# A change to a kernel

A Trainium2 kernel in raw Bass. Each change is traced through the code before it is run; then its result is given, and at the end why.

## The inputs

From the reference program:

~~~python
kernel_name = 'mk_cond_resid_d1_seqx_r2_73e926'
_drawn_inputs = setup_inputs
def setup_inputs(seed: int=0):
    np.random.seed(seed)
    _w = jnp.asarray
    def _rec_inputs():
        import jax
        import jax.numpy as jnp
        _rk = jax.random.key(seed)
        x = 0.0001044 + 1 * jax.random.normal(jax.random.fold_in(_rk, 1), (16, 512, 512), jnp.float32)
        _lenS = 512 - jax.random.randint(jax.random.fold_in(_rk, 7), (16,), 0, max(1, 512 // 4) + 1, jnp.int32)
        _lenS2 = 512 - jax.random.randint(jax.random.fold_in(_rk, 8), (16,), 0, max(1, 512 // 4) + 1, jnp.int32)
        cond_1024 = 0.00141218 + 0.997886 * jax.random.normal(jax.random.fold_in(_rk, 11), (16, 512), jnp.float32)
        return (x, cond_1024)
    x, cond_1024 = _rec_inputs()
    def _L0_cond_setup():
        import jax, jax.numpy as jnp
        import numpy as np
        B, T, C = (64, 256, 512)
        key = jax.random.key(seed)
        ks = jax.random.split(key, 17)
        s_in = 1.0 / np.sqrt(C)
        def lin(kw, kb, fan_in):
            s = 1.0 / np.sqrt(fan_in)
            W = jax.random.uniform(kw, (C, fan_in), jnp.float32, -s, s)
            b = jax.random.uniform(kb, (C,), jnp.float32, -s, s)
            return (W, b)
        Wxz, bxz = lin(ks[0], ks[1], C)
        Whz, bhz = lin(ks[2], ks[3], C)
        Wxr, bxr = lin(ks[4], ks[5], C)
        Whr, bhr = lin(ks[6], ks[7], C)
        Wxh, bxh = lin(ks[8], ks[9], C)
        Whh, bhh = lin(ks[10], ks[11], C)
        Whq, bhq = lin(ks[12], ks[13], C)
        X = jax.random.normal(ks[14], (B, T, C), jnp.float32)
        h0 = jax.random.normal(ks[15], (B, C), jnp.float32)
        return {'X': X, 'h0': h0, 'Wxz': Wxz, 'bxz': bxz, 'Whz': Whz, 'bhz': bhz, 'Wxr': Wxr, 'bxr': bxr, 'Whr': Whr, 'bhr': bhr, 'Wxh': Wxh, 'bxh': bxh, 'Whh': Whh, 'bhh': bhh, 'Whq': Whq, 'bhq': bhq}
    _L0_cond_all = _L0_cond_setup()
    _L0_cond_in = {k: v for k, v in _L0_cond_all.items() if k in ('Wxz', 'bxz', 'Whz', 'bhz', 'Wxr', 'bxr', 'Whr', 'bhr', 'Wxh', 'bxh', 'Whh', 'bhh', 'Whq', 'bhq')}
    del _L0_cond_all
    return {'x': x, 'cond_1024': cond_1024, 'L0_cond_Wxz': _L0_cond_in['Wxz'], 'L0_cond_bxz': _L0_cond_in['bxz'], 'L0_cond_Whz': _L0_cond_in['Whz'], 'L0_cond_bhz': _L0_cond_in['bhz'], 'L0_cond_Wxr': _L0_cond_in['Wxr'], 'L0_cond_bxr': _L0_cond_in['bxr'], 'L0_cond_Whr': _L0_cond_in['Whr'], 'L0_cond_bhr': _L0_cond_in['bhr'], 'L0_cond_Wxh': _L0_cond_in['Wxh'], 'L0_cond_bxh': _L0_cond_in['bxh'], 'L0_cond_Whh': _L0_cond_in['Whh'], 'L0_cond_bhh': _L0_cond_in['bhh'], 'L0_cond_Whq': _L0_cond_in['Whq'], 'L0_cond_bhq': _L0_cond_in['bhq']}
def setup_inputs(seed=0):
    import zlib
    import numpy as np
    out = dict(_drawn_inputs(seed))
    spreads = {}
    factors = {'cond_1024': 3.353,
     'L0_cond_bxz': 22.801,
     'L0_cond_Whz': 4.098,
     'L0_cond_bhz': 24.378,
     'L0_cond_Wxr': 8.0,
     'L0_cond_bxr': 200.0,
     'L0_cond_Whr': 8.0,
     'L0_cond_bhr': 200.0,
     'L0_cond_bxh': 4.701,
     'L0_cond_bhh': 4.614}
    for name, (base, spread) in spreads.items():
        noise = np.random.default_rng([zlib.crc32(name.encode()), seed]).standard_normal(out[name].shape)
        drawn = base * np.exp(spread * noise) if base else spread * noise
        out[name] = jnp.asarray(drawn.astype(out[name].dtype))
    for name, factor in factors.items():
        out[name] = (out[name] * factor).astype(out[name].dtype)
    return out
~~~

## The kernel

This version passes the check below. Parts that the changes do not touch are left out, as marked.

~~~python
from contextlib import ExitStack
import concourse.bass as bass
from concourse import mybir
F32 = mybir.dt.float32
ALU = mybir.AluOpType
ACT = mybir.ActivationFunctionType
PE = mybir.EngineType.PE
P = 128
G = 4
Q = 32
B = 16
C = G * P
R, Z, H = range(3)
PARTS = [(0, 1), (1, 2), (2, 4)]
N = len(PARTS)
BLOCK = 96
HALF = 2 * BLOCK
COLS = 2 * HALF
X_OF = {1: 4, 2: 5, 3: 3, 4: 6, 5: 0, 6: 1, 7: 2}
W_OF = {1: 4, 2: 5, 3: 6, 4: 3, 5: 0, 6: 1, 7: 2}
X_RAW = {(0, 0): 0, (0, 1): 1, (1, 1): 2, (1, 0): 3}
W_RAW = {(0, 0): 0, (1, 0): 1, (1, 1): 2, (0, 1): 3}
FIRST, SECOND = (1, 2, 4), (5, 6, 7, 3)
PLACE = {b: n for n, b in enumerate(FIRST + SECOND)}
V0, V1, U1, T1, T2, T3, T4 = 4, 5, 6, 0, 1, 2, 3
def gru(nc, x_t, x_res, h0, w_x, w_h, w_q, b_gate, b_out, out):
# ... lines 27 to 29 left out
    YW = P // 2
    with ExitStack() as ctx:
        def sb(name, shape):
            return ctx.enter_context(nc.sbuf_tensor(name, shape, F32))
        def bank(name):
            return ctx.enter_context(nc.psum_tensor(name, [P, 512], F32))
        def sem(name):
            return ctx.enter_context(nc.semaphore(name))
        w_all = sb("w_all", [P, 8, 2 * G * HALF])
        w_sub = sb("w_sub", [P, 4, 7, G * BLOCK])
        wh = [sb(f"wh{g}", [P, G, C]) for g in range(3)]
        wq = sb("wq", [P, G, C])
        bias_in = sb("bias_in", [2, G, 512])
        ones = sb("ones", [2, Q])
# ... lines 44 to 71 left out
        pre_t = [sb(f"pre_t{g}", [P, G, Q]) for g in range(3)]
        r_gate = sb("r_gate", [P, G, B])
        z_gate = sb("z_gate", [P, G, B])
        u_bank = [bank("u_bank0"), bank("u_bank1")]
        v_bank = bank("v_bank")
        y_bank = bank("y_bank")
        a_bank = bank("a_bank")
        b_bank = bank("b_bank")
        c_bank = bank("c_bank")
        d_bank = bank("d_bank")
# ... lines 82 to 85 left out
        wh_loaded = [sem(f"wh_loaded{g}") for g in range(3)]
        wq_loaded = sem("wq_loaded")
# ... lines 88 to 101 left out
        x_loaded = sem("x_loaded")
        s_ready = {n: sem(f"s{n}_ready") for n in range(1, 5)}
        x_sub_made = sem("x_sub_made")
        p1a_done, p2a_done, p3a_done, p4a_done, p5a_done, p6a_done, p7a_done = (
            sem(f"p{a}a_done") for a in range(1, 8))
        p1d_done, p2d_done, p3d_done, p4d_done, p5d_done, p6d_done, p7d_done = (
            sem(f"p{a}d_done") for a in range(1, 8))
        a_started, d_started = sem("a_started"), sem("d_started")
# ... lines 110 to 118 left out
        u_put = [sem("u_put0"), sem("u_put1")]
        v_put = [sem("v_put0"), sem("v_put1")]
# ... lines 121 to 123 left out
        yt_ready = [sem(f"yt{n}_ready") for n in range(1, 5)]
# ... lines 125 to 150 left out
        state_ready = [sem(f"state_ready{h}") for h in range(N)]
        block = ctx.enter_context(nc.Block())
        Q16_AT, Q5_AT, Q7_AT, Y_AT = 0, YW, 2 * YW, (3 * YW, 3 * YW + P)
        RH = 2 * P
        def flat(t):
            return t.rearrange("p m b -> p (m b)")
        def gate_rows(g, par, rows):
            if g == Z:
                return v_bank[rows, P * par:P * (par + 1)]
            at = 0 if g == R else P
            return u_bank[par][rows, at:at + P]
        def gate_part(g, par, a, b):
            if g == Z:
                return v_bank[:, P * par + Q * a:P * par + Q * b]
            at = 0 if g == R else P
            return u_bank[par][:, at + Q * a:at + Q * b]
        def state_before(c):
            par, s = divmod(c, 2)
            return states[:, 1 - par, :, 2 * B:3 * B] if s == 0 else states[:, par, :, B:2 * B]
        def w_block(slot, j, l):
            return w_all[:, slot].rearrange("p (j t l c) -> p j t l c", j=2, t=G, l=2)[:, j, :, l, :]
        def w_summed(n, slot):
            return w_sub[:, n - 1, slot].rearrange("p (t c) -> p t c", t=G)
        def turn_loop(eng, turn):
            turn(0)
            turn(1)
            with eng.Fori(2, turns - 2) as n:
                turn(n)
            turn(turns - 2, begins=False)
            turn(turns - 1, ends=False, begins=False)
        @block.sync
        def _(sp):
            def load_x(k):
                sp.dma_start(x_all[:, 4:8], x_t[k + 2]).then_inc(x_loaded, 16)
            def load_res(k, par):
                sp.dma_start(y_io[:, par], x_res[k]).then_inc(y_loaded[par], 16)
            def store(k, par):
                sp.wait_ge(y_added, k + 1)
                sp.dma_start(out[k], y_io[:, par]).then_inc(stored[par], 16)
            def turn(n, ends=True, begins=True):
                first = isinstance(n, int) and n == 0
                for odd in range(2):
                    i = 2 * n + odd
                    if odd == 0 and begins and not first:
                        sp.wait_ge(x_sub_made, 4 * n)
                        sp.wait_ge(p4a_done, n)
                        load_x(n)
                    if not first:
                        for par in range(2):
                            sp.wait_ge(stored[par], 16 * (i - 1))
                            load_res(2 * i - 2 + par, par)
                    if not first or odd == 1:
                        for par in range(2):
                            store(2 * i - 2 + par, par)
            sp.dma_start(x_plain[:, 0, 0:2], x_t[0][:, 0:2]).then_inc(x_first_loaded, 16)
            sp.dma_start(w_all[:, 4:6], w_x[:, 0:2]).then_inc(wx_loaded[0], 16)
            sp.dma_start(h0_in[:], h0).then_inc(h0_loaded, 16)
            sp.dma_start(w_all[:, 6:8], w_x[:, 2:4]).then_inc(wx_loaded[1], 16)
            sp.dma_start(x_plain[:, 0, 2:4], x_t[0][:, 2:4]).then_inc(x_second_loaded, 16)
            for g in range(3):
                sp.dma_start(wh[g][:], w_h[g]).then_inc(wh_loaded[g], 16)
            sp.dma_start(x_plain[:, 1], x_t[1]).then_inc(x_rest_loaded, 16)
            load_x(0)
            sp.wait_ge(wh_loaded[Z], 16)
            sp.dma_start(wq[:], w_q).then_inc(wq_loaded, 16)
            sp.dma_start(bias_out[:], b_out).then_inc(bias_out_loaded, 16)
            load_res(0, 0)
            load_res(1, 1)
            turn_loop(sp, turn)
            for par in range(2):
                sp.wait_ge(stored[par], 16 * (2 * turns - 1))
                load_res(pairs - 2 + par, par)
            for par in range(2):
                store(pairs - 2 + par, par)
            for par in range(2):
                sp.wait_ge(stored[par], 32 * turns)
        @block.gpsimd
        def _(pool):
            def output_biases():
                pool.wait_ge(bias_out_loaded, 16)
                nc.gpsimd.tensor_copy(bias_q[:, 0:YW], bias_out[:, 0:YW])
                nc.gpsimd.tensor_tensor(bias_q[:, YW:2 * YW], bias_out[:, YW:P], bias_out[:, 0:YW], ALU.subtract)
                nc.gpsimd.memset(bias_q[:, 2 * YW:3 * YW], 0.0).then_inc(bias_q_ready, 1)
            def x_sum(n, k):
                x00, x01, x11, x10 = (x_all[:, 4 + m] for m in range(4))
                s = {m: x_all[:, m - 1] for m in range(1, 5)}
                if n == 1:
                    pool.wait_ge(x_loaded, 16 * (k + 1))
                    nc.gpsimd.tensor_tensor(s[1], x10, x11, ALU.add).then_inc(s_ready[1], 1)
                elif n == 2:
                    pool.wait_ge(s_ready[1], k + 1)
                    nc.gpsimd.tensor_tensor(s[2], s[1], x00, ALU.subtract).then_inc(s_ready[2], 1)
                elif n == 4:
                    pool.wait_ge(s_ready[2], k + 1)
                    nc.gpsimd.tensor_tensor(s[4], x01, s[2], ALU.subtract).then_inc(s_ready[4], 1)
                else:
                    nc.gpsimd.tensor_tensor(s[3], x00, x10, ALU.subtract).then_inc(s_ready[3], 1)
# ... lines 248 to 265 left out
            def combine(op, made, z, x, k):
                pool.wait_ge(made, 7 * k + op - 1) if op > 1 or not isinstance(k, int) or k > 0 else None
                of = {1: (x(0, 0), z(1), z(2)), 2: (z(6), z(1), z(6)), 3: (z(3), z(5), z(3)),
                      4: (x(0, 1), z(6), z(3)), 5: (z(7), z(6), z(7)), 6: (x(1, 0), z(7), z(4)),
                      7: (x(1, 1), z(7), z(5))}[op]
                nc.gpsimd.tensor_tensor(*of, ALU.add).then_inc(made, 1)
            def part(i, l, row=None, cols=None):
                at = HALF * cols + BLOCK * l
                if row is None:
                    return x_parts[:].rearrange("p (a i) c -> p a i c", a=2)[:, :, i, at:at + BLOCK]
                return x_parts[:, 2 * row + i, at:at + BLOCK]
            def combine_11(op, k):
                if op == 1:
                    pool.wait_ge(z11a_out, k + 1)
                    wait_put(v_put[0], 2 * (k + 1))
                elif op == 2:
                    pool.wait_ge(z11d_out, k + 1)
                elif op == 6:
                    wait_put(v_put[1], 2 * (k + 1))
                combine(op, made_11, lambda b: z_of[:, 0, PLACE[b]], lambda i, l: part(i, l, 0, 0), k)
            def combine_21(op, k):
                if op == 1:
                    pool.wait_ge(z21a_out, k + 1)
                    wait_put(v_put[0], 2 * (k + 1) + 1)
                elif op == 2:
                    pool.wait_ge(z21d_out, k + 1)
                elif op == 6:
                    wait_put(v_put[1], 2 * (k + 1) + 1)
                combine(op, made_21, lambda b: z_of[:, 2, PLACE[b]], lambda i, l: part(i, l, 1, 0), k)
# ... lines 295 to 306 left out
            def wait_put(put, count):
                pool.wait_ge(put, count)
            def after_state(t):
                pool.wait_ge(state_ready[N - 1], t + 1)
            def after_sums(i):
                pool.wait_ge(ys4_ready, i + 1)
            def after_reset(t):
                pool.wait_ge(reset_ready[N - 1], t + 1)
            def after_kept(t):
                pool.wait_ge(kept_ready, t + 1)
            def w_t3(m):
                at = slice(m * G * BLOCK, (m + 1) * G * BLOCK)
                nc.gpsimd.tensor_tensor(w_all[:, T3, at], w_all[:, U1, at], w_all[:, 7, at], ALU.subtract
                                        ).then_inc(t_ready[T3], 1)
            def w_sub3(slot):
                if slot in t_ready:
                    pool.wait_ge(t_ready[slot], 4 if slot == T3 else 2 if slot == T4 else 1)
                nc.gpsimd.tensor_tensor(w_summed(3, slot), w_block(slot, 1, 1), w_block(slot, 0, 1), ALU.subtract
                                        ).then_inc(w_sub3_made, 1)
# ... lines 326 to 445 left out
        def _(pe):
            def x_products(to, a, blocks, only=None):
                x, w = X_OF[a], W_OF[a]
                x_raw = x_all[:, x].rearrange("p (i j q) -> p i j q", i=2, j=2)
                for at, b in enumerate(blocks):
                    if only is not None and at not in only:
                        continue
                    of = {1: x_raw[:, 0, 0], 2: x_raw[:, 0, 1], 4: x_raw[:, 1, 1], 3: x_sub[:, 3, x],
                          5: x_sub[:, 0, x], 6: x_sub[:, 1, x], 7: x_sub[:, 2, x]}[b]
                    by = {1: lambda: w_block(w, 0, 0), 2: lambda: w_block(w, 1, 0), 3: lambda: w_block(w, 1, 1),
                          4: lambda: w_summed(4, w), 5: lambda: w_summed(1, w), 6: lambda: w_summed(2, w),
                          7: lambda: w_summed(3, w)}[b]()
                    for j in range(G):
                        mm = nc.tensor.matmul(to[Q * j:Q * (j + 1), BLOCK * at:BLOCK * (at + 1)], of, by[:, j, :],
                                              start=False, stop=True, skip_group_check=True)
                return mm
            def plain(q, to, cols, width):
                n, p = divmod(q, 4)
                row, i = divmod(p, 2)
                for m in range(G):
                    k, j = divmod(m, 2)
                    x = x_plain[:, n, X_RAW[row, k]].rearrange("p (i j q) -> p i j q", i=2, j=2)[:, i, j]
                    w = [w_all[:, 4 + W_RAW[k, l]].rearrange("p (j t c) -> p j t c", j=2, t=G)[:, j] for l in range(2)]
                    for t in range(G):
                        rows = slice(Q * t, Q * (t + 1))
                        for l in range(2):
                            lo, hi = max(cols, HALF * l), min(cols + width, HALF * (l + 1))
                            if lo < hi:
                                mm = nc.tensor.matmul(to(rows, lo, hi), x, w[l][:, t, lo - HALF * l:hi - HALF * l],
                                                      start=False, stop=(m == G - 1), skip_group_check=True)
                return mm
            def plain_to_gates(q):
                par = q % 2
                plain(q, lambda rows, lo, hi: u_bank[par][rows, lo:hi], 0, RH)
                plain(q, lambda rows, lo, hi: v_bank[rows, P * par + lo - RH:P * par + hi - RH], RH, P)
            def plain_to(q, to):
                plain(q, lambda rows, lo, hi: to[rows, lo:hi], 0, COLS).then_inc(plain_done, 1)
            def y_product(at, of, w):
                for m in range(half):
                    for j in range(G):
                        mm = nc.tensor.matmul(y_bank[Q * j:Q * (j + 1), at:at + YW], of(m), w(m, j), start=False,
                                              stop=(m == half - 1), skip_group_check=True)
                return mm
            def state(par, part):
                return lambda m: states[:, par, part * half + m, B:3 * B]
            def state_sum(n):
                return lambda m: h_sum[n][:, m, :]
            def wq_part(part, col):
                return lambda m, j: wq[:, part * half + m, P * j + col:P * j + col + YW]
            def wq_of(n):
                return lambda m, j: wq_sum[n - 1][:, m, YW * j:YW * (j + 1)]
            def q1():
                y_product(Q16_AT, state(0, 0), wq_part(0, 0)).then_inc(q1_done, 1)
            def q2():
                y_product(Y_AT[0], state(0, 1), wq_part(1, 0)).then_inc(q2_done, 1)
            def q3():
                y_product(Y_AT[0] + YW, state_sum(4), wq_part(1, YW)).then_inc(q34_done, 1)
            def q4():
                y_product(Y_AT[1], state(1, 1), wq_of(4))
            def q5():
                y_product(Q5_AT, state_sum(1), wq_of(1)).then_inc(q57_done, 1)
            def q6():
                y_product(Q16_AT, state_sum(2), wq_of(2)).then_inc(q6_done, 1)
            def q7():
                y_product(Q7_AT, state_sum(3), wq_of(3))
            def project_y(par):
                to, at = ((a_bank, 0), (y_bank, Y_AT[1]))[par]
                for m in range(G):
                    for h, (a, _) in enumerate(PARTS):
                        if m == a:
                            pe.wait_ge(state_ready[h], 2 * pairs - 1 + 2 * par)
                    for j in range(G):
                        mm = nc.tensor.matmul(to[Q * j:Q * (j + 1), at:at + P],
                                              states[:, par, m, B:3 * B], wq[:, m, P * j:P * (j + 1)], start=False,
                                              stop=(m == G - 1), skip_group_check=True)
                return mm
            def recur(g, t, c):
                par, s = divmod(c, 2)
                if isinstance(t, int) and t == 0:
                    pe.wait_ge(wh_loaded[g], 16)
                for m in range(G):
                    for h, (a, _) in enumerate(PARTS):
                        if m == a and g == R:
                            pe.wait_ge(state_ready[h], t + 1)
                        if m == a and g == H:
                            pe.wait_ge(reset_ready[h], t + 1)
                    if g == H:
                        of = reset_state[:, m, B:2 * B] if s == 0 else reset_state[:, m, :]
                    else:
                        of = state_before(c)[:, m] if s == 0 else states[:, par, m, 0:2 * B]
                    rows = B if s == 0 else 2 * B
                    for j in range(G):
                        mm = nc.tensor.matmul(gate_rows(g, par, slice(Q * j, Q * j + rows)), of,
                                              wh[g][:, m, P * j:P * (j + 1)], start=False,
                                              stop=(m == G - 1), skip_group_check=True)
                mm.then_inc(pre_done[g], 1)
            def half_turn(i, t, x_gap, first=False, end=False):
                for c in range(4):
                    par, s = divmod(c, 2)
                    if s == 0 and not (first and par == 0):
                        if first:
                            pass
                        else:
                            pe.wait_ge(u_put[par], i)
                    recur(R, t + c, c)
                    if first and c == 0:
                        plain_to(2, a_bank)
                    if s == 0 and not first:
                        pe.wait_ge(v_put[par], i)
                    recur(Z, t + c, c)
                    if first and c == 0:
                        plain_to(3, b_bank)
                    if c == 0:
                        pe.wait_ge(ys2_ready, i + 1)
                        q6()
                    elif c == 1:
                        pe.wait_ge(q16_copied, i + 1)
                        q7()
                    elif c == 2:
                        if end:
                            pe.wait_ge(yv_b_put, i)
                        else:
                            pe.wait_ge(q_filled, i + 1)
                        q4()
                    elif not end:
                        pe.wait_ge(yv_a_put, i + 1)
                        q2()
                    recur(H, t + c, c)
                    x_gap(c)
                    if c == 1:
                        pe.wait_ge(yt_ready[0], 2)
                        q5()
                    elif c == 2:
                        pe.wait_ge(ys4_ready, i + 1)
                        pe.wait_ge(wq_loaded, 16)
                        q3()
                        if not end:
                            q1()
                    elif c == 3 and end:
                        pe.wait_ge(y_filled, 2)
                        project_y(0).then_inc(y_projected, 1)
            def plain_gap(c):
                if c == 0:
                    pe.wait_ge(x_rest_loaded, 16)
                elif c >= 2:
                    pe.wait_ge(bank_ready, c - 1)
                plain_to(4 + c, (c_bank, d_bank, a_bank, b_bank)[c])
            def batch_begins(c, n):
                if c == 0:
                    pe.wait_ge(a_started, n + 1)
                    pe.wait_ge(x_loaded, 16 * (n + 1))
                    pe.wait_ge(w_sub_made, 3)
                    x_products(a_bank, 1, FIRST).then_inc(p1a_done, 1)
                elif c == 1:
                    pe.wait_ge(b_put_a, n + 1)
                    pe.wait_ge(s_ready[2], n + 1)
                    pe.wait_ge(w_sub_made, 9)
                    x_products(a_bank, 6, FIRST).then_inc(p6a_done, 1)
                    x_products(b_bank, 2, FIRST).then_inc(p2a_done, 1)
                elif c == 2:
                    pe.wait_ge(c_put_a, n + 1)
                    pe.wait_ge(s_ready[3], n + 1)
                    pe.wait_ge(s_ready[4], n + 1)
                    pe.wait_ge(w_sub_made, 15)
                    x_products(a_bank, 7, FIRST).then_inc(p7a_done, 1)
                    x_products(c_bank, 3, FIRST, (0, 1))
                else:
                    x_products(c_bank, 3, FIRST, (2,)).then_inc(p3a_done, 1)
                    pe.wait_ge(b_started_a, n + 1)
                    pe.wait_ge(w_sub_made, 18)
                    x_products(b_bank, 5, FIRST).then_inc(p5a_done, 1)
                    pe.wait_ge(d_started, n + 1)
                    pe.wait_ge(x_sub_made, 4 * n + 4)
                    pe.wait_ge(w_sub3_made, 1)
                    x_products(d_bank, 1, SECOND).then_inc(p1d_done, 1)
            def batch_goes_on(c, n):
                if c == 0:
                    pe.wait_ge(z22a_out, n + 1)
                    x_products(a_bank, 4, FIRST).then_inc(p4a_done, 1)
                    pe.wait_ge(b_put_d, n + 1)
                    pe.wait_ge(w_sub3_made, 5)
                    x_products(d_bank, 6, SECOND).then_inc(p6d_done, 1)
                elif c == 1:
                    x_products(b_bank, 2, SECOND).then_inc(p2d_done, 1)
                    pe.wait_ge(c_put_d, n + 1)
                    x_products(d_bank, 7, SECOND, (0,))
                elif c == 2:
                    x_products(d_bank, 7, SECOND, (1, 2, 3)).then_inc(p7d_done, 1)
                    x_products(c_bank, 3, SECOND, (0,))
                else:
                    x_products(c_bank, 3, SECOND, (1, 2, 3)).then_inc(p3d_done, 1)
                    pe.wait_ge(b_started_d, n + 1)
                    pe.wait_ge(w_sub3_made, 6)
                    x_products(b_bank, 5, SECOND).then_inc(p5d_done, 1)
            def batch_ends(n):
                pe.wait_ge(z22d_out, n)
                pe.wait_ge(w_sub3_made, 7)
                x_products(d_bank, 4, SECOND).then_inc(p4d_done, 1)
            def batch_gap(c, n, later):
                with pe.If(later):
                    batch_goes_on(c, n)
                with pe.Else():
                    if c == 0:
                        with pe.If(n):
                            batch_ends(n)
                    batch_begins(c, n)
            def last_gap(c, n):
                if c == 0:
                    batch_ends(n)
            pe.wait_ge(zeros_ready, 1)
            for j in range(G):
                nc.tensor.matmul(y_bank[Q * j:Q * (j + 1), :], zeros[:, 0:Q], zeros[:], start=True, stop=True)
            pe.wait_ge(ones_ready, 1)
            pe.wait_ge(bias_loaded, 16)
            for to, at, cols in ((b_bank, 0, COLS), (u_bank[0], 0, RH), (v_bank, RH, RH), (u_bank[1], 0, RH),
                                 (a_bank, 0, COLS), (c_bank, 0, COLS), (d_bank, 0, COLS)):
                for j in range(G):
                    mm = nc.tensor.matmul(to[Q * j:Q * (j + 1), 0:cols], ones[:], bias_in[:, j, at:at + cols],
                                          start=True, stop=True)
                if to is b_bank:
                    mm.then_inc(biases_in, 1)
            pe.wait_ge(x_first_loaded, 16)
            pe.wait_ge(wx_loaded[0], 16)
# ... lines 669 to 683 left out
        def _(act):
            def fill_q():
                nc.scalar.copy(y_bank[:, 0:3 * YW], bias_q[:]).then_inc(q_filled, 1)
            def copy_q1(i):
                act.wait_ge(q1_done, i + 1)
                nc.scalar.copy(y_bank[:, Y_AT[0]:Y_AT[0] + YW], y_bank[:, Q16_AT:Q16_AT + YW]).then_inc(yv_a_put, 1)
            def put_u(par, values):
                nc.scalar.copy(u_bank[par][:, 0:RH], values[:, 0:RH]).then_inc(u_put[par], 1)
            def put_v(par, values):
                nc.scalar.copy(v_bank[:, P * par:P * (par + 1)], values[:, RH:COLS]).then_inc(v_put[par], 1)
            def x_part(p, n):
                row, i = divmod(p, 2)
                if isinstance(n, int) and n < 2:
                    act.wait_ge(plain_out, 4 * n + p - 1)
                    return x_first[:, 4 * n + p - 2]
                act.wait_ge(made_x2, 7 * (n - 2) + (7 if i else 4))
                act.wait_ge(made_21 if row else made_11, 7 * (n - 2) + (7 if i else 4))
                return x_parts[:, p]
            def keep_plain(q):
                act.wait_ge(plain_done, q - 1)
                of = (c_bank, d_bank, a_bank, b_bank)[q % 4]
                nc.scalar.copy(x_first[:, q - 2], of[:, 0:COLS]).then_inc(plain_out, 1)
            n_first, n_second = 3 * BLOCK, 4 * BLOCK
            def start_a(k):
                if not isinstance(k, int) or k > 0:
                    act.wait_ge(z21a_out, k)
                nc.scalar.copy(a_bank[:, 0:n_first], start_of[:, 0, 0:n_first]).then_inc(a_started, 1)
            def start_d(k):
                if not isinstance(k, int) or k > 0:
                    act.wait_ge(z21d_out, k)
                nc.scalar.copy(d_bank[:, 0:n_second], start_of[:, 1]).then_inc(d_started, 1)
            def start_b_a(k):
                act.wait_ge(z11a_out, k + 1)
                nc.scalar.copy(b_bank[:, 0:n_first], start_of[:, 2, 0:n_first]).then_inc(b_started_a, 1)
            def start_b_d(k):
                act.wait_ge(z11d_out, k + 1)
                nc.scalar.copy(b_bank[:, 0:n_second], start_of[:, 3]).then_inc(b_started_d, 1)
            def a_to_b(k):
                act.wait_ge(p1a_done, k + 1)
                if not isinstance(k, int) or k > 0:
                    act.wait_ge(p5d_out, k)
                nc.scalar.copy(b_bank[:, 0:n_first], a_bank[:, 0:n_first]).then_inc(b_put_a, 1)
            def a_to_c(k):
                act.wait_ge(p6a_done, k + 1)
                if not isinstance(k, int) or k > 0:
                    act.wait_ge(z12d_out, k)
                nc.scalar.copy(c_bank[:, 0:n_first], a_bank[:, 0:n_first]).then_inc(c_put_a, 1)
            def d_to_b(k):
                act.wait_ge(p1d_done, k + 1)
                act.wait_ge(p5a_out, k + 1)
                nc.scalar.copy(b_bank[:, 0:n_second], d_bank[:, 0:n_second]).then_inc(b_put_d, 1)
            def d_to_c(k):
                act.wait_ge(p6d_done, k + 1)
                act.wait_ge(z12a_out, k + 1)
                nc.scalar.copy(c_bank[:, 0:n_second], d_bank[:, 0:n_second]).then_inc(c_put_d, 1)
            def z_place(z, blocks):
                at = 0 if blocks == n_first else 3
                return z_of[:, z, at:at + blocks // BLOCK].rearrange("p b c -> p (b c)")
            def z11_first(k):
                act.wait_ge(p2a_done, k + 1)
                if not isinstance(k, int) or k > 0:
                    act.wait_ge(made_11, 7 * k)
                nc.scalar.copy(z_place(0, n_first), b_bank[:, 0:n_first]).then_inc(z11a_out, 1)
            def z11_second(k):
                act.wait_ge(p2d_done, k + 1)
                nc.scalar.copy(z_place(0, n_second), b_bank[:, 0:n_second]).then_inc(z11d_out, 1)
            def z21_first(k):
                act.wait_ge(p4a_done, k + 1)
                if not isinstance(k, int) or k > 0:
                    act.wait_ge(made_21, 7 * k)
                nc.scalar.copy(z_place(2, n_first), a_bank[:, 0:n_first]).then_inc(z21a_out, 1)
            def z21_second(k):
                act.wait_ge(p4d_done, k + 1)
                nc.scalar.copy(z_place(2, n_second), d_bank[:, 0:n_second]).then_inc(z21d_out, 1)
            def p5_out_first(k):
                act.wait_ge(p5a_done, k + 1)
                if not isinstance(k, int) or k > 0:
                    act.wait_ge(z22a_out, k)
                    act.wait_ge(z12a_out, k)
                nc.scalar.copy(p5_first[:], b_bank[:, 0:n_first]).then_inc(p5a_out, 1)
            def p5_out_second(k):
                act.wait_ge(p5d_done, k + 1)
                if not isinstance(k, int) or k > 0:
                    act.wait_ge(z22d_out, k)
                    act.wait_ge(z12d_out, k)
                nc.scalar.copy(p5_second[:], b_bank[:, 0:n_second]).then_inc(p5d_out, 1)
# ... lines 770 to 858 left out
            def turn_pre(g, par, part, done):
                a, b = part
                nc.vector.transpose(flat(pre_t[g][:, a:b]), gate_part(g, par, a, b)).then_inc(done, 1)
            def add_y(par, loads, y):
                dve.wait_ge(y_loaded[par], 16 * loads)
                nc.vector.tensor_tensor(y_io[:, par, :], y, y_io[:, par, :], ALU.add).then_inc(y_added, 1)
            def outputs(par):
                return y_bank[:, Y_AT[par]:Y_AT[par] + P]
# ... lines 867 to 877 left out
            def put_y(i):
                q5, q7 = (y_bank[:, at:at + YW] for at in (Q5_AT, Q7_AT))
                dve.wait_ge(q16_copied, i + 1)
                dve.wait_ge(q57_done, i + 1)
                nc.vector.tensor_tensor(q167[:], q16[:], q7, ALU.add).then_inc(q167_ready, 1)
                nc.vector.tensor_tensor(y_bank[:, Y_AT[0] + YW:Y_AT[0] + P], q16[:], q5, ALU.add)
                dve.wait_ge(q167_ready, i)
                nc.vector.tensor_tensor(y_bank[:, Y_AT[1] + YW:Y_AT[1] + P], q167[:], q5, ALU.add).then_inc(y_u_put, 1)
            def output_weight_sum(n, m):
                v, u = (wq[:].rearrange("p m (j c) -> p m j c", j=G)[:, :, :, c:c + YW] for c in (0, YW))
                t = [w.rearrange("p m (j c) -> p m j c", j=G) for w in wq_sum]
                of = ((u[:, m], v[:, m]), (u[:, half + m], t[0][:, m]), (u[:, half + m], u[:, m]),
                      (v[:, half + m], t[1][:, m]))[n]
                if n % 2 == 1:
                    dve.wait_ge(yt_ready[n // 2], m + 1)
                nc.vector.tensor_tensor(t[n][:, m], *of, ALU.subtract).then_inc(yt_ready[n], 1)
# ... lines 894 to 905 left out
            def w_t4(h):
                at = slice(h * G * HALF, (h + 1) * G * HALF)
                dve.wait_ge(t_ready[T2], 1)
                nc.vector.tensor_tensor(w_all[:, T4, at], w_all[:, V1, at], w_all[:, T2, at], ALU.subtract
                                        ).then_inc(t_ready[T4], 1)
            def z_place(z, lo, hi):
                return z_of[:, z, lo:hi].rearrange("p b c -> p (b c)")
            n_first, n_second = 3 * BLOCK, 4 * BLOCK
            def read_x2(k):
                if not isinstance(k, int) or k > 0:
                    dve.wait_ge(made_x2, 7 * k)
            def z22_first(k):
                dve.wait_ge(p7a_done, k + 1)
                dve.wait_ge(p5a_out, k + 1)
                read_x2(k)
                nc.vector.tensor_tensor(z_place(3, 0, 3), a_bank[:, 0:n_first], p5_first[:], ALU.add
                                        ).then_inc(z22a_out, 1)
            def z12_first(k):
                dve.wait_ge(p3a_done, k + 1)
                dve.wait_ge(p5a_out, k + 1)
                read_x2(k)
                nc.vector.tensor_tensor(z_place(1, 0, 3), c_bank[:, 0:n_first], p5_first[:], ALU.add
                                        ).then_inc(z12a_out, 1)
            def z22_second(k):
                dve.wait_ge(p7d_done, k + 1)
                dve.wait_ge(p5d_out, k + 1)
                nc.vector.tensor_tensor(z_place(3, 3, 7), d_bank[:, 0:n_second], p5_second[:], ALU.add
                                        ).then_inc(z22d_out, 1)
            def z12_second(k):
                dve.wait_ge(p3d_done, k + 1)
                dve.wait_ge(p5d_out, k + 1)
                nc.vector.tensor_tensor(z_place(1, 3, 7), c_bank[:, 0:n_second], p5_second[:], ALU.add
                                        ).then_inc(z12d_out, 1)
            def renew(t, h, par, s):
                a, b = PARTS[h]
                dve.wait_ge(cand_ready[h], t + 1)
                for m in range(a, b):
                    mm = nc.vector.tensor_tensor_scan(
                        scanned[:, par, m, (1 + s) * B:(2 + s) * B, :].rearrange("p b k -> p (b k)"),
                        scan_by[:, m].rearrange("p b k -> p (b k)"), scan_on[:, m].rearrange("p b k -> p (b k)"),
                        0.0, ALU.mult, ALU.add)
                mm.then_inc(state_ready[h], 1)
# ... lines 948 to 1039 left out
_W = "L0_cond_"
def kernel(**inputs):
# ... lines 1042 to 1047 left out
    pairs = steps // 2
    def by_block(v):
        return v.reshape(*v.shape[:-1], G, Q, G).swapaxes(-1, -2).reshape(v.shape)
    def weight(name, blocked):
        w = _np.asarray(inputs[_W + name]).T.reshape(P, G, C)
        return by_block(w) if blocked else w
    def bias(name):
        return _np.asarray(inputs[_W + name])
    def in_rows(v):
        return _np.repeat(v.reshape(G, -1), Q, axis=0)
    def in_rhz(r, h, z):
        return _np.concatenate([v.reshape(*v.shape[:-1], G, P) for v in (r, h, z)], axis=-1)
    blocks = x.reshape(batch, steps // 8, 2, 2, 2, P, 2, 2).transpose(1, 5, 2, 6, 3, 7, 4, 0)
    rows = _np.stack([blocks[:, :, a, k] for a, k in X_RAW], axis=2)
    w_x = in_rhz(*(weight("Wx" + g, True) for g in "rhz")).reshape(P, 2, 2, G, 2, HALF)
    b_rhz = _np.stack([in_rhz(*(by_block(bias(a + g)) for g in "rhz")) for a in ("bx", "bh")])
    data = {
        "x_t": rows.reshape(steps // 8, P, 4, P),
        "x_res": x.reshape(batch, pairs, 2, G, P).transpose(1, 3, 2, 0, 4).reshape(pairs, P, P),
        "h0": _np.asarray(inputs["cond_1024"]).T.reshape(P, G, batch),
        "b_gate": _np.concatenate([b_rhz, b_rhz[..., 2 * P:]], axis=-1),
        "b_out": in_rows(bias("bhq")),
        "w_q": weight("Whq", False),
        "w_x": _np.stack([w_x[:, k, :, :, c] for k, c in W_RAW], axis=1).reshape(P, 4, -1),
# ... lines 1072 to 1076 left out
    for name, v in data.items():
        v = _np.ascontiguousarray(v)
        arrays[f"in_{name}"] = v
        a[name] = nc.dram_tensor(f"in_{name}", v.shape, _mybir.dt.from_np(v.dtype), kind="ExternalInput").ap()
    out = nc.dram_tensor("out", (pairs, P, P), _mybir.dt.float32, kind="ExternalOutput").ap()
# ... lines 1082 to 1087 left out
~~~

## The check

Each version is built for the chip and then run in the instruction-level simulator with its race detector on. The run must end, and the outputs must be finite and agree with the reference within bounds. A version can fail by a data race, a semaphore race, a deadlock, NaN or inf, wrong values, a read of memory that it has not written, or a refusal by the build. The simulator fills memory that was never written with NaN and refuses most reads of bytes that still belong to an earlier tile.

## Change 1, to the kernel above

~~~diff
--- before.py
+++ after.py
@@ -11,6 +11,7 @@
 B = 16
 C = G * P
 R, Z, H = range(3)
+JOINT = (2,)
 PARTS = [(0, 1), (1, 2), (2, 4)]
 N = len(PARTS)
 BLOCK = 96
@@ -37,7 +38,7 @@
             return ctx.enter_context(nc.semaphore(name))
         w_all = sb("w_all", [P, 8, 2 * G * HALF])
         w_sub = sb("w_sub", [P, 4, 7, G * BLOCK])
-        wh = [sb(f"wh{g}", [P, G, C]) for g in range(3)]
+        wh = sb("wh", [P, 3, G, C])
         wq = sb("wq", [P, G, C])
         bias_in = sb("bias_in", [2, G, 512])
         ones = sb("ones", [2, Q])
@@ -151,18 +152,18 @@
         state_ready = [sem(f"state_ready{h}") for h in range(N)]
         block = ctx.enter_context(nc.Block())
         Q16_AT, Q5_AT, Q7_AT, Y_AT = 0, YW, 2 * YW, (3 * YW, 3 * YW + P)
-        RH = 2 * P
+        RZ = 2 * P
         def flat(t):
             return t.rearrange("p m b -> p (m b)")
         def gate_rows(g, par, rows):
-            if g == Z:
+            if g == H:
                 return v_bank[rows, P * par:P * (par + 1)]
-            at = 0 if g == R else P
+            at = P * g
             return u_bank[par][rows, at:at + P]
         def gate_part(g, par, a, b):
-            if g == Z:
+            if g == H:
                 return v_bank[:, P * par + Q * a:P * par + Q * b]
-            at = 0 if g == R else P
+            at = P * g
             return u_bank[par][:, at + Q * a:at + Q * b]
         def state_before(c):
             par, s = divmod(c, 2)
@@ -208,7 +209,7 @@
             sp.dma_start(w_all[:, 6:8], w_x[:, 2:4]).then_inc(wx_loaded[1], 16)
             sp.dma_start(x_plain[:, 0, 2:4], x_t[0][:, 2:4]).then_inc(x_second_loaded, 16)
             for g in range(3):
-                sp.dma_start(wh[g][:], w_h[g]).then_inc(wh_loaded[g], 16)
+                sp.dma_start(wh[:, g], w_h[g]).then_inc(wh_loaded[g], 16)
             sp.dma_start(x_plain[:, 1], x_t[1]).then_inc(x_rest_loaded, 16)
             load_x(0)
             sp.wait_ge(wh_loaded[Z], 16)
@@ -476,8 +477,8 @@
                 return mm
             def plain_to_gates(q):
                 par = q % 2
-                plain(q, lambda rows, lo, hi: u_bank[par][rows, lo:hi], 0, RH)
-                plain(q, lambda rows, lo, hi: v_bank[rows, P * par + lo - RH:P * par + hi - RH], RH, P)
+                plain(q, lambda rows, lo, hi: u_bank[par][rows, lo:hi], 0, RZ)
+                plain(q, lambda rows, lo, hi: v_bank[rows, P * par + lo - RZ:P * par + hi - RZ], RZ, P)
             def plain_to(q, to):
                 plain(q, lambda rows, lo, hi: to[rows, lo:hi], 0, COLS).then_inc(plain_done, 1)
             def y_product(at, of, w):
@@ -519,11 +520,11 @@
                                               states[:, par, m, B:3 * B], wq[:, m, P * j:P * (j + 1)], start=False,
                                               stop=(m == G - 1), skip_group_check=True)
                 return mm
-            def recur(g, t, c):
+            def recur(g, t, c, joint=False):
                 par, s = divmod(c, 2)
                 if isinstance(t, int) and t == 0:
                     pe.wait_ge(wh_loaded[g], 16)
-                for m in range(G):
+                for m in range(1 if joint and g == Z else 0, G):
                     for h, (a, _) in enumerate(PARTS):
                         if m == a and g == R:
                             pe.wait_ge(state_ready[h], t + 1)
@@ -535,24 +536,25 @@
                         of = state_before(c)[:, m] if s == 0 else states[:, par, m, 0:2 * B]
                     rows = B if s == 0 else 2 * B
                     for j in range(G):
-                        mm = nc.tensor.matmul(gate_rows(g, par, slice(Q * j, Q * j + rows)), of,
-                                              wh[g][:, m, P * j:P * (j + 1)], start=False,
-                                              stop=(m == G - 1), skip_group_check=True)
+                        at = slice(Q * j, Q * j + rows)
+                        if joint and g == R and m == 0:
+                            mm = nc.tensor.matmul(u_bank[par][at, 0:RZ].rearrange("p (g c) -> p g c", g=2), of,
+                                                  wh[:, R:Z + 1, m, P * j:P * (j + 1)], start=False,
+                                                  stop=False, skip_group_check=True)
+                        else:
+                            mm = nc.tensor.matmul(gate_rows(g, par, at), of, wh[:, g, m, P * j:P * (j + 1)],
+                                                  start=False, stop=(m == G - 1), skip_group_check=True)
                 mm.then_inc(pre_done[g], 1)
             def half_turn(i, t, x_gap, first=False, end=False):
                 for c in range(4):
                     par, s = divmod(c, 2)
-                    if s == 0 and not (first and par == 0):
-                        if first:
-                            pass
-                        else:
-                            pe.wait_ge(u_put[par], i)
-                    recur(R, t + c, c)
+                    joint = c in JOINT and not first
+                    if s == 0 and not first:
+                        pe.wait_ge(u_put[par], i)
+                    recur(R, t + c, c, joint)
                     if first and c == 0:
                         plain_to(2, a_bank)
-                    if s == 0 and not first:
-                        pe.wait_ge(v_put[par], i)
-                    recur(Z, t + c, c)
+                    recur(Z, t + c, c, joint)
                     if first and c == 0:
                         plain_to(3, b_bank)
                     if c == 0:
@@ -566,20 +568,26 @@
                             pe.wait_ge(yv_b_put, i)
                         else:
                             pe.wait_ge(q_filled, i + 1)
+                            if first:
+                                pe.wait_ge(wq_loaded, 16)
+                            if joint:
+                                q1()
                         q4()
                     elif not end:
                         pe.wait_ge(yv_a_put, i + 1)
                         q2()
+                    if s == 0 and not first:
+                        pe.wait_ge(v_put[par], i)
                     recur(H, t + c, c)
                     x_gap(c)
                     if c == 1:
-                        pe.wait_ge(yt_ready[0], 2)
+                        if first:
+                            pe.wait_ge(yt_ready[0], 2)
                         q5()
                     elif c == 2:
                         pe.wait_ge(ys4_ready, i + 1)
-                        pe.wait_ge(wq_loaded, 16)
                         q3()
-                        if not end:
+                        if not end and not joint:
                             q1()
                     elif c == 3 and end:
                         pe.wait_ge(y_filled, 2)
@@ -593,54 +601,59 @@
             def batch_begins(c, n):
                 if c == 0:
                     pe.wait_ge(a_started, n + 1)
-                    pe.wait_ge(x_loaded, 16 * (n + 1))
+                    x_products(a_bank, 1, FIRST, (0, 1))
                     pe.wait_ge(w_sub_made, 3)
-                    x_products(a_bank, 1, FIRST).then_inc(p1a_done, 1)
+                    x_products(a_bank, 1, FIRST, (2,)).then_inc(p1a_done, 1)
                 elif c == 1:
                     pe.wait_ge(b_put_a, n + 1)
-                    pe.wait_ge(s_ready[2], n + 1)
+                    x_products(a_bank, 6, FIRST, (0, 1))
                     pe.wait_ge(w_sub_made, 9)
-                    x_products(a_bank, 6, FIRST).then_inc(p6a_done, 1)
+                    x_products(a_bank, 6, FIRST, (2,)).then_inc(p6a_done, 1)
                     x_products(b_bank, 2, FIRST).then_inc(p2a_done, 1)
                 elif c == 2:
                     pe.wait_ge(c_put_a, n + 1)
-                    pe.wait_ge(s_ready[3], n + 1)
-                    pe.wait_ge(s_ready[4], n + 1)
+                    x_products(a_bank, 7, FIRST, (0, 1))
                     pe.wait_ge(w_sub_made, 15)
-                    x_products(a_bank, 7, FIRST).then_inc(p7a_done, 1)
+                    x_products(a_bank, 7, FIRST, (2,)).then_inc(p7a_done, 1)
                     x_products(c_bank, 3, FIRST, (0, 1))
                 else:
                     x_products(c_bank, 3, FIRST, (2,)).then_inc(p3a_done, 1)
                     pe.wait_ge(b_started_a, n + 1)
+                    x_products(b_bank, 5, FIRST, (0,))
+                    pe.wait_ge(d_started, n + 1)
+                    x_products(b_bank, 5, FIRST, (1,))
                     pe.wait_ge(w_sub_made, 18)
-                    x_products(b_bank, 5, FIRST).then_inc(p5a_done, 1)
-                    pe.wait_ge(d_started, n + 1)
+                    x_products(b_bank, 5, FIRST, (2,)).then_inc(p5a_done, 1)
                     pe.wait_ge(x_sub_made, 4 * n + 4)
+                    x_products(d_bank, 1, SECOND, (0, 1))
                     pe.wait_ge(w_sub3_made, 1)
-                    x_products(d_bank, 1, SECOND).then_inc(p1d_done, 1)
+                    x_products(d_bank, 1, SECOND, (2, 3)).then_inc(p1d_done, 1)
             def batch_goes_on(c, n):
                 if c == 0:
                     pe.wait_ge(z22a_out, n + 1)
                     x_products(a_bank, 4, FIRST).then_inc(p4a_done, 1)
                     pe.wait_ge(b_put_d, n + 1)
+                    x_products(d_bank, 6, SECOND, (0, 1))
                     pe.wait_ge(w_sub3_made, 5)
-                    x_products(d_bank, 6, SECOND).then_inc(p6d_done, 1)
+                    x_products(d_bank, 6, SECOND, (2, 3)).then_inc(p6d_done, 1)
                 elif c == 1:
                     x_products(b_bank, 2, SECOND).then_inc(p2d_done, 1)
                     pe.wait_ge(c_put_d, n + 1)
                     x_products(d_bank, 7, SECOND, (0,))
                 elif c == 2:
                     x_products(d_bank, 7, SECOND, (1, 2, 3)).then_inc(p7d_done, 1)
-                    x_products(c_bank, 3, SECOND, (0,))
+                    x_products(c_bank, 3, SECOND, (0, 1))
                 else:
-                    x_products(c_bank, 3, SECOND, (1, 2, 3)).then_inc(p3d_done, 1)
+                    x_products(c_bank, 3, SECOND, (2, 3)).then_inc(p3d_done, 1)
                     pe.wait_ge(b_started_d, n + 1)
+                    x_products(b_bank, 5, SECOND, (0, 1))
                     pe.wait_ge(w_sub3_made, 6)
-                    x_products(b_bank, 5, SECOND).then_inc(p5d_done, 1)
+                    x_products(b_bank, 5, SECOND, (2, 3)).then_inc(p5d_done, 1)
             def batch_ends(n):
                 pe.wait_ge(z22d_out, n)
+                x_products(d_bank, 4, SECOND, (0, 1))
                 pe.wait_ge(w_sub3_made, 7)
-                x_products(d_bank, 4, SECOND).then_inc(p4d_done, 1)
+                x_products(d_bank, 4, SECOND, (2, 3)).then_inc(p4d_done, 1)
             def batch_gap(c, n, later):
                 with pe.If(later):
                     batch_goes_on(c, n)
@@ -657,7 +670,7 @@
                 nc.tensor.matmul(y_bank[Q * j:Q * (j + 1), :], zeros[:, 0:Q], zeros[:], start=True, stop=True)
             pe.wait_ge(ones_ready, 1)
             pe.wait_ge(bias_loaded, 16)
-            for to, at, cols in ((b_bank, 0, COLS), (u_bank[0], 0, RH), (v_bank, RH, RH), (u_bank[1], 0, RH),
+            for to, at, cols in ((b_bank, 0, COLS), (u_bank[0], 0, RZ), (v_bank, RZ, RZ), (u_bank[1], 0, RZ),
                                  (a_bank, 0, COLS), (c_bank, 0, COLS), (d_bank, 0, COLS)):
                 for j in range(G):
                     mm = nc.tensor.matmul(to[Q * j:Q * (j + 1), 0:cols], ones[:], bias_in[:, j, at:at + cols],
@@ -688,9 +701,9 @@
                 act.wait_ge(q1_done, i + 1)
                 nc.scalar.copy(y_bank[:, Y_AT[0]:Y_AT[0] + YW], y_bank[:, Q16_AT:Q16_AT + YW]).then_inc(yv_a_put, 1)
             def put_u(par, values):
-                nc.scalar.copy(u_bank[par][:, 0:RH], values[:, 0:RH]).then_inc(u_put[par], 1)
+                nc.scalar.copy(u_bank[par][:, 0:RZ], values[:, 0:RZ]).then_inc(u_put[par], 1)
             def put_v(par, values):
-                nc.scalar.copy(v_bank[:, P * par:P * (par + 1)], values[:, RH:COLS]).then_inc(v_put[par], 1)
+                nc.scalar.copy(v_bank[:, P * par:P * (par + 1)], values[:, RZ:COLS]).then_inc(v_put[par], 1)
             def x_part(p, n):
                 row, i = divmod(p, 2)
                 if isinstance(n, int) and n < 2:
@@ -705,6 +718,7 @@
                 nc.scalar.copy(x_first[:, q - 2], of[:, 0:COLS]).then_inc(plain_out, 1)
             n_first, n_second = 3 * BLOCK, 4 * BLOCK
             def start_a(k):
+                act.wait_ge(x_loaded, 16 * (k + 1))
                 if not isinstance(k, int) or k > 0:
                     act.wait_ge(z21a_out, k)
                 nc.scalar.copy(a_bank[:, 0:n_first], start_of[:, 0, 0:n_first]).then_inc(a_started, 1)
@@ -720,11 +734,14 @@
                 nc.scalar.copy(b_bank[:, 0:n_second], start_of[:, 3]).then_inc(b_started_d, 1)
             def a_to_b(k):
                 act.wait_ge(p1a_done, k + 1)
+                act.wait_ge(s_ready[2], k + 1)
                 if not isinstance(k, int) or k > 0:
                     act.wait_ge(p5d_out, k)
                 nc.scalar.copy(b_bank[:, 0:n_first], a_bank[:, 0:n_first]).then_inc(b_put_a, 1)
             def a_to_c(k):
                 act.wait_ge(p6a_done, k + 1)
+                act.wait_ge(s_ready[3], k + 1)
+                act.wait_ge(s_ready[4], k + 1)
                 if not isinstance(k, int) or k > 0:
                     act.wait_ge(z12d_out, k)
                 nc.scalar.copy(c_bank[:, 0:n_first], a_bank[:, 0:n_first]).then_inc(c_put_a, 1)
@@ -1055,17 +1072,17 @@
         return _np.asarray(inputs[_W + name])
     def in_rows(v):
         return _np.repeat(v.reshape(G, -1), Q, axis=0)
-    def in_rhz(r, h, z):
-        return _np.concatenate([v.reshape(*v.shape[:-1], G, P) for v in (r, h, z)], axis=-1)
+    def by_jt(r, z, h):
+        return _np.concatenate([v.reshape(*v.shape[:-1], G, P) for v in (r, z, h)], axis=-1)
     blocks = x.reshape(batch, steps // 8, 2, 2, 2, P, 2, 2).transpose(1, 5, 2, 6, 3, 7, 4, 0)
     rows = _np.stack([blocks[:, :, a, k] for a, k in X_RAW], axis=2)
-    w_x = in_rhz(*(weight("Wx" + g, True) for g in "rhz")).reshape(P, 2, 2, G, 2, HALF)
-    b_rhz = _np.stack([in_rhz(*(by_block(bias(a + g)) for g in "rhz")) for a in ("bx", "bh")])
+    w_x = by_jt(*(weight("Wx" + g, True) for g in "rzh")).reshape(P, 2, 2, G, 2, HALF)
+    b_rzh = _np.stack([by_jt(*(by_block(bias(a + g)) for g in "rzh")) for a in ("bx", "bh")])
     data = {
         "x_t": rows.reshape(steps // 8, P, 4, P),
         "x_res": x.reshape(batch, pairs, 2, G, P).transpose(1, 3, 2, 0, 4).reshape(pairs, P, P),
         "h0": _np.asarray(inputs["cond_1024"]).T.reshape(P, G, batch),
-        "b_gate": _np.concatenate([b_rhz, b_rhz[..., 2 * P:]], axis=-1),
+        "b_gate": _np.concatenate([b_rzh, b_rzh[..., 2 * P:]], axis=-1),
         "b_out": in_rows(bias("bhq")),
         "w_q": weight("Whq", False),
         "w_x": _np.stack([w_x[:, k, :, :, c] for k, c in W_RAW], axis=1).reshape(P, 4, -1),
~~~

### Trace

1. The hunks in order.
- `JOINT = (2,)`; `wh` becomes one tensor `[P, 3, G, C]`, loaded as `wh[:, g]` on `wh_loaded[g]`.
- `RH` becomes `RZ`: `u_bank[par]` holds R at 0:128 and Z at 128:256, `v_bank` holds H.
- `recur` gains `joint`: one R+Z matmul at `m == 0`; Z then starts at `m = 1`.
- `half_turn`: the `v_put` wait moves before H; the `wq_loaded` wait moves before `q4`, first half turn only; `q1()` moves before `q4()` when joint; `yt_ready[0]` is waited only when first.
- `batch_begins`, `batch_goes_on`, `batch_ends`: products split with `only`; the `w_sub_made` and `w_sub3_made` waits move later; the `x_loaded` and `s_ready[2..4]` waits leave PE.
- ACT `start_a`, `a_to_b`, `a_to_c` gain those waits.
- Host: column order `rzh`.

2. Layout. `RZ = 256`, `COLS = 384`. Host columns are r, z, h; `put_u` copies 0:256 into `u_bank`, `put_v` copies 256:384 into `v_bank`. `b_gate` is 384 columns plus `b_rzh[..., 2 * P:]`, so `(v_bank, RZ, RZ)` reads h, h. `gate_rows` and `gate_part` agree with this. `wh` keeps its 3 × 4 × 512 × 4 = 24576 bytes per partition.

3. Joint matmul. At c = 2, s = 0, rows = 16. The output is `[16, 2, 128]`, 256 fp32, inside one bank. The moving operand is `wh[:, 0:2, 0, P*j:P*(j+1)]` with a g step of 2048 elements, inside the row of 6144 and under the 16-bit step limit. It reads `wh[:, Z]`, for which PE waited on `wh_loaded[Z]` at t = 0, and joint never holds when first. Sums: R gets m = 0 jointly and 1..3 singly, Z the same. It writes the Z columns earlier than a separate Z pass would. The guard is `pe.wait_ge(u_put[1], i)`, and `put_u` overwrote those same 256 columns. Legal and complete.

4. New bank sharing. PE now writes Z into `u_bank[par]` directly after R, while DVE transposes R out of that bank on `pre_done[R]`. The Trainium skill, "PSUM — Partial Sum Buffer", states that two engines on one bank and quadrant collide even at disjoint columns. `gate_part` spans all 128 partitions, so the overlap is possible on the chip. The DVE waits before `turn_pre` are left out. Likewise the waits in front of `put_u` and `put_v`, which now overwrite Z and H, are left out. This stays an open risk, not a printed proof.

5. Waits relayed through ACT. PE needs `x_loaded ≥ 16(n+1)` for slot `X_OF[1] = 4`. ACT waits for it in `start_a(k)`, the copy increments `a_started`, and PE waits `a_started ≥ n + 1`. The chain holds. `s_ready[2]` (slot `X_OF[6] = 1`) rides on `b_put_a`; `s_ready[3]`, `s_ready[4]` (slots 2, 3) on `c_put_a`. Can `x_loaded` be met by a different increment? The next load waits `p4a_done ≥ n`, which follows `a_started`, so no. A deadlock would need Pool or SP to wait, directly or through other engines, on ACT work queued behind these waits; the Pool and ACT `turn` bodies are left out.

6. Split FIRST products. `FIRST = (1, 2, 4)`: at 0 and 1 use `w_block(w, 0, 0)` and `w_block(w, 1, 0)`, at 2 uses `w_summed(4, w)`.
- c = 0: w = `W_OF[1] = 4` (V0, raw, waited on `wx_loaded[0]`). The summed block follows `w_sub_made ≥ 3`.
- c = 1: w = `W_OF[6] = 1` = T2, a computed slot, read before `w_sub_made ≥ 9`. c = 2: w = 2 = T3, written by Pool `w_t3`, read before `≥ 15`. c = 3: w = 0 = T1 before `≥ 18`.
Whether T1..T3 are complete through another chain depends on the start-up code and `sub_sum`, both left out.

7. Split SECOND products. `SECOND = (5, 6, 7, 3)`: at 0, 1 use `w_summed(1)`, `w_summed(2)`, outside `batch_ends` covered by `w_sub_made ≥ 18` or earlier counts; at 2 uses `w_summed(3)` and follows the `w_sub3_made` wait at counts 1, 5, 6, 7. The order of the slots in that count is left out. `d_started` is still waited before `d_bank` is written. Moving `c_bank` at 1 into c = 2 touches the same bank after the same `c_put_d` wait.

8. `wq_loaded` and `yt_ready[0]`. In the first half turn `q1` and `q3` follow the wait at c = 2. If that half turn is traced with `first=True` once, later trips inherit both waits by PE order. Closed.

9. The moved `q1`. `q1` accumulates `state(0, 0)`, that is `states[:, 0, m, B:3*B]` for m = 0, 1, into `y_bank[:, 0:64]`. Those states are renewed at c = 0 and c = 1; `recur(R)` at c = 2 waits `state_ready[h] ≥ t + 3`, which covers both. The seed comes from `fill_q`, and `pe.wait_ge(q_filled, i + 1)` stands directly before `q1()`. Inputs and seed are in order.

10. What `q1_done` used to imply. The old order at c = 2 was `q4`, H, gap, `q3`, `q1`. The Trainium skill, "TensorE: Matmul & The Clock Gate", states that matmuls start and end in program order, so `q1_done` also meant that `q4` and `q3` had finished in `y_bank`. The new order for i ≥ 1 is `q1`, `q4`, H, gap, `q3`. `copy_q1(i)` waits only `act.wait_ge(q1_done, i + 1)`, then reads `y_bank[:, 0:64]` and writes `y_bank[:, 192:256]` on all partitions. With YW = 64, `Y_AT = (192, 320)`. `q4` writes `y_bank[:, 320:384]` right after `q1`, with no wait between them; `q3` writes 256:320 after `ys4_ready` only. No printed line orders the ACT copy against `q4` or `q3`. The columns are disjoint (0:64 and 192:256 against 320:384 and 256:320), yet bank and quadrants are the same, as in step 4. The first trip affected is i = 1, c = 2. Where ACT calls `copy_q1` is left out.

11. Is that sharing new in kind? In the passing version `q2` waits `yv_a_put`, so at this spot PE stayed out of `y_bank` during the copy. `put_y` waits `q57_done`, raised by `q5`, the last `y_bank` product at c = 1. The passing version, however, ran `recur(H)` into `u_bank[par]` columns 128:256 only after `reset_ready`, so R reads were finished there too. Both places were kept apart by bank before the change; steps 4 and 10 remove that separation. Against this: in the passing code DVE transposes H of par 0 step 0 from `u_bank[0]`, and at c = 0 to 1 R waits `state_ready`, which follows those reads. No printed case shows a same-bank overlap being accepted.

12. Weighing. Values, shapes and operands close in steps 2, 3, 8 and 9. Step 4 gives an overlap of a PE write with a DVE read in `u_bank[0]` already at t = 0: `recur(Z)` has no printed wait on the R transpose, apart from the delay of `plain_to(2, a_bank)`. Step 10 gives a possible second in `y_bank` from i = 1, unless a left-out line orders the copy. Step 6 gives a possible unordered read of T2, T3 or T1. All three are data races; the deadlock of step 5 rests on unseen lines and ranks below. The forecast is a data race, most likely a PSUM bank conflict in `u_bank`, with a pass remaining if only overlapping bytes are counted and the T slots are covered by an unseen chain.

Verdict before the run: it fails with a data race (chance of passing: 42 in 100).

### Result

The version failed with a data race.

~~~text
PsumBankConflict: PSUM bank conflict (core 0): PE WRITE(u_bank0) and the earlier DVE READ(u_bank0) both use PSUM bank 0, partitions 0-31, and nothing orders them: the earlier instruction is DVE instruction #5 and engine PE is only synchronized with DVE instructions through #1.
Prior Instruction I-3650 : DVE StreamTranspose out=[dt.float32@pre_t0_set+64:[[128, 128], [1, 64]]] in=[dt.float32@u_bank0_set+64:[[512, 128], [1, 64]]]  update:S[r_turned2]++1
Current Instruction I-805 :  PE Matmult wait:S[wh_loaded1]>=16 out=[dt.float32@u_bank0_set+128:[[512, 16], [1, 128]]] in=[dt.float32@wh_set+2048:[[6144, 128], [1, 128]], dt.float32@scanned_set+449:[[768, 128], [2, 16]]] start_tensor_calc=False stop_tensor_calc=False tile_size=(128, 32) tile_position=(0, 0) 
~~~

## Trying a fix

Step 4 found this: the PE write to columns 128:256 is `recur(Z)` with `wh_loaded1`, and DVE #5 is the R transpose of columns 64:128. PE knows DVE only through #1. Issuing Z before R puts every Z write behind `pre_done[R]`. Step 10's sibling, `q1` before `q4`, is taken back too.

~~~diff
--- before.py
+++ after.py
@@ -525,7 +525,7 @@
                 if isinstance(t, int) and t == 0:
                     pe.wait_ge(wh_loaded[g], 16)
-                for m in range(1 if joint and g == Z else 0, G):
+                for m in range(1 if joint and g == R else 0, G):
                     for h, (a, _) in enumerate(PARTS):
-                        if m == a and g == R:
+                        if m == a and g == Z:
                             pe.wait_ge(state_ready[h], t + 1)
                         if m == a and g == H:
@@ -538,5 +538,5 @@
                     for j in range(G):
                         at = slice(Q * j, Q * j + rows)
-                        if joint and g == R and m == 0:
+                        if joint and g == Z and m == 0:
                             mm = nc.tensor.matmul(u_bank[par][at, 0:RZ].rearrange("p (g c) -> p g c", g=2), of,
                                                   wh[:, R:Z + 1, m, P * j:P * (j + 1)], start=False,
@@ -552,8 +552,8 @@
                     if s == 0 and not first:
                         pe.wait_ge(u_put[par], i)
-                    recur(R, t + c, c, joint)
+                    recur(Z, t + c, c, joint)
                     if first and c == 0:
                         plain_to(2, a_bank)
-                    recur(Z, t + c, c, joint)
+                    recur(R, t + c, c, joint)
                     if first and c == 0:
                         plain_to(3, b_bank)
@@ -571,6 +571,4 @@
                             if first:
                                 pe.wait_ge(wq_loaded, 16)
-                            if joint:
-                                q1()
                         q4()
                     elif not end:
@@ -588,5 +586,5 @@
                         pe.wait_ge(ys4_ready, i + 1)
                         q3()
-                        if not end and not joint:
+                        if not end:
                             q1()
                     elif c == 3 and end:
~~~

The last R matmul now follows all Z matmuls, so a transpose released by `pre_done[R]` meets no PE write in its bank. The state waits move to Z, which comes first; counts and sums stay. `q1` ends the `y_bank` work before its copy again. This rests on DVE turning R before Z, which is likely but left out. The waits before `put_u` and `put_v`, and step 6's early reads of T slots, remain risks. A pass is somewhat more likely than not. Chance of passing: 60 in 100.

The patched version passed the check.

The pass, not run on a chip, confirms that no conflict is left between Z's writes and the R transpose. The patch cures it, and the joint matmul stays. It gives up R before Z, so R's sums and `pre_done[R]` come after all of Z, and the early `q1()`. That hunk was not tested alone, so step 10's overlap is not proven. The try's sentence that Z writes stand behind `pre_done[R]` is wrong as to order: every Z write comes before that increment, which is why a wait for it covers them. That DVE turns R before Z was a guess at left-out lines, marked likely.

## Why change 1 failed

The rule comes from the message and from the Trainium skill, "PSUM — Partial Sum Buffer": two engines on one bank and quadrant collide even at disjoint columns.

In the original kernel columns 128:256 of `u_bank` held H, which `recur` wrote only after `pe.wait_ge(reset_ready[h], t + 1)`, which likely follows the R transposes (DVE lines left out).

A chip would be harmed when the two overlap in time: that page reports `PSUM_COLLISION`, status 1004 and wrong read data.

The trace in hindsight. Steps 4 and 12 decided it: Z beside R in `u_bank[0]`, unordered against the R transpose. Steps 4 and 11 leaned on left-out DVE waits, and the message settles that disjoint columns count. Step 11 is wrong that both places were kept apart by bank: only Z and R were. In `y_bank` the copy and the products shared the bank, and order kept them apart, by `q1_done` after `q4` and `q3` and by the `yv_a_put` wait before `q2`. Step 12 is too strong where it calls all three findings data races: steps 6 and 10 gave only possible ones, and the patched version keeps step 6's reads and passes. Step 10's early `q1()` was reported by no message and is absent from the patched version, where `q1()` follows `q3()` again, so it was never run to a verdict. The patched version keeps the joint matmul of step 3, the relayed waits of step 5 and the split products of steps 6 and 7. Its pass shows that the check finds no race or deadlock in them, nor in the waits before `put_u` and `put_v`; the left-out lines that order them remain unseen.

To carry over. When a change moves a matmul output into another PSUM bank, list every other engine's access to that bank and quadrant and find the wait that orders each against the new write. Disjoint columns do not separate them.
